# A change to a kernel

A Trainium2 kernel in raw Bass. Each change is traced through the code before it is run; then its result is given, and at the end why.

## The inputs

From the reference program:

~~~python
kernel_name = 'mk_conv_preact_d1_conv_nchw128_13a5b9'
~~~

The reference program's inputs, by name, type and shape:

~~~text
x: float32 [2, 128, 256, 256]
L0_conv_D: float32 [1, 128]
L0_conv_A_re0: float32 [128, 64]
L0_conv_A_im0: float32 [128, 64]
L0_conv_C_re0: float32 [2, 128, 64]
L0_conv_C_im0: float32 [2, 128, 64]
L0_conv_log_dt0: float32 [128]
L0_conv_A_re1: float32 [128, 64]
L0_conv_A_im1: float32 [128, 64]
L0_conv_C_re1: float32 [2, 128, 64]
L0_conv_C_im1: float32 [2, 128, 64]
L0_conv_log_dt1: float32 [128]
~~~

## The kernel

This version passes the check below. Parts that the changes do not touch are left out, as marked.

~~~python
import math
from contextlib import ExitStack
import concourse.bass as bass
from concourse import mybir
ALU = mybir.AluOpType
ACT = mybir.ActivationFunctionType
AX = mybir.AxisListType
F32 = mybir.dt.float32
F16 = mybir.dt.float16
I32 = mybir.dt.int32
BF16 = mybir.dt.bfloat16
P = 128
B, C, L = 2, 128, 256
N = 64
GC = 4
G = C // GC
UNITS = G * B
PAIRS = UNITS * 2
LOW, HIGH = 32, 8
ENT = LOW + HIGH
PART = 16
PARTS = C // PART
STRIPS = 4
SECOND = {"ang": (), "whole": (), "frac": (), "sine": (0, 0, 0), "expo": (1, 1, 2),
          "mod": (2, 3, 3), "prod": (4, 5, 5), "swap": 6, "a": (5, 6), "b": (7, 7), "sum": (8, 8),
          "mode": 10, "rows": 11, "high": 12, "low": 12, "y": 13, "ybc": 14}
LATER = {"ang": (1, 1, 2), "whole": (3, 3, 4), "frac": (3, 4, 5), "sine": (5, 6, 7), "expo": (5, 6, 7),
         "mod": (8, 9, 9), "prod": (10, 11, 12), "swap": 13, "a": (13, 14), "b": (15, 16), "sum": (18, 19),
         "mode": 21, "rows": 22, "high": 23, "low": 24, "y": 25, "ybc": 26}
THIRD_BEGINS = 4
PIECES = ((0, HIGH), (HIGH, HIGH + LOW // 2), (HIGH + LOW // 2, ENT))
U_SCALE = 64.0
T_SCALE = float(2 ** 15)
Z_SCALE = 2.0 ** -15
Y_SCALE = 1.0 / (U_SCALE * T_SCALE * Z_SCALE * T_SCALE)
GN_EPS = 1e-5
TINY = 1e-30
MAGIC = 1.5 * 2 ** 23
TWO_PI = 2.0 * math.pi
TP1 = 6.28125
TP2 = float(round((TWO_PI - TP1) * 2 ** 22) / 2 ** 22)
TP3 = TWO_PI - TP1 - TP2
LN2_HI = 0.693359375
LN2_LO = math.log(2.0) - LN2_HI
SPLIT_LEAD = 3
VAR_LEAD = 4
MEAN_LEAD = 8
STAT_LEAD = 12
ROW = GC * 2 * L
W_COLS = L + 2
def conv_block(nc, x, D, params, coefs, out):
    x_v = x.rearrange("b (g c) (p s) w -> b g p c (s w)", c=GC, s=2)
    out_v = out.rearrange("b (g c) (p s) w -> b g p c (s w)", c=GC, s=2)
    v_dram = nc.dram_tensor("v_rows", [C, 2, 2, 2 * L], F16, kind="Internal")
    ctx = ExitStack()
    with ctx:
        def sb(name, shape, dt=F32, where=ctx):
            return where.enter_context(nc.sbuf_tensor(name, shape, dt))
        def pb(name, shape, where=ctx):
            return where.enter_context(nc.psum_tensor(name, shape, F32))
        def sem(name):
            return ctx.enter_context(nc.semaphore(name))
        x_sb = sb("x_sb", [P, 8, GC, 2 * L])
        W = sb("W", [P, 2, GC * 4, W_COLS], F16)
        d_bc = sb("d_bc", [P, C])
        y_bc = sb("y_bc", [P, C])
        ones = sb("ones", [P, P])
        eps_gn = sb("eps_gn", [P, 1])
# ... lines 69 to 83 left out
        steps = sb("steps", [P, ENT + HIGH])
        ang = sb("ang", [P, 2, ENT * 2 * PART])
        osc = sb("osc", [P, 2, ENT * 2 * PART])
        g_a = sb("g_a", [P, 2, 2 * HIGH * 2 * PART])
# ... lines 88 to 99 left out
        gen = ExitStack()
        srcs = sb("srcs", [P, 14, 2, N], where=gen)
        a_in = sb("a_in", [P, 4 * N + 2], where=gen)
        c_in = sb("c_in", [P, 2, 2, 2, N], where=gen)
        dt = sb("dt", [P, 2], where=gen)
        dt_pow = sb("dt_pow", [P, 2], where=gen)
        th = sb("th", [P, 2, 2 * N], where=gen)
        tau = sb("tau", [P, 2, 2 * N], where=gen)
        turns = sb("turns", [P, 2, 2 * N], where=gen)
        em = sb("em", [P, 2 * N], where=gen)
        ep = sb("ep", [P, 2 * N], where=gen)
        sin1 = sb("sin1", [P, 2 * N], where=gen)
        sinh = sb("sinh", [P, 2 * N], where=gen)
        sinh2 = sb("sinh2", [P, 2 * N], where=gen)
        wk = sb("wk", [P, 3, 2 * N], where=gen)
        kw = sb("kw", [P, 12, 2 * N], where=gen)
        kc = sb("kc", [P, 4, 2, 2 * N], where=gen)
        xz = sb("xz", [P, 2 * N], where=gen)
        gen.close()
        t_sb = sb("t_sb", [P, 4, GC, 2 * L])
        a_re = a_in[:, 0:2 * N]
        a_im = a_in[:, 2 * N:4 * N]
        ldt = a_in[:, 4 * N:4 * N + 2]
        genp = ExitStack()
        p_turn = pb("p_turn", [P, 2, 512], where=genp)
        p_kturn = pb("p_kturn", [P, 2, 512], where=genp)
        genp.close()
        z_ps = pb("z_ps", [P, 2, 2, 512])
        genq = ExitStack()
        p_first = pb("p_first", [P, 2, 512], where=genq)
        genq.close()
        y_ps = pb("y_ps", [P, 2, 512])
        st_ps = pb("st_ps", [P, 512])
        gen_ps = pb("gen_ps", [P, 512])
# ... lines 134 to 159 left out
        g_expo = sem("exponents_ready")
        g_mod = sem("moduli_ready")
        g_tab = sem("tables_ready")
        g_swap = sem("exchanged_in_psum")
        g_ga = sem("g_a_ready")
        g_gb = sem("g_b_ready")
        g_sum = sem("g_ready")
        g_mode = sem("mode_sums_in_psum")
        g_row = sem("rows_in_sbuf")
        g_l1 = sem("row_scale_chain")
        g_vhi = sem("v_hi_ready")
        g_vlo = sem("v_lo_ready")
        g_vfirst = [sem(f"first_v_rows_stored_axis{a}") for a in range(2)]
        g_vout = sem("v_rows_stored")
        g_yps = sem("y_factor_in_psum")
        g_ybc = sem("y_factor_chain")
        x_loaded = [sem(f"x_loaded{i}") for i in range(8)]
        w_first = [sem(f"first_axis_loaded_pair{n}") for n in range(2)]
        w_second = [sem(f"second_axis_loaded_pair{n}") for n in range(2)]
        w_loaded = [sem(f"w_loaded{i}") for i in range(2)]
        stored = [sem(f"stored{i}") for i in range(4)]
        bn_done = sem("bn_done")
        agg_done = sem("agg_done")
        stat_ps = sem("partition_sums_in_psum")
        negm_done = sem("negm_done")
        dev_done = sem("dev_done")
        ve_done = sem("ve_done")
        rec_done = sem("inverse_root_ready")
        nw_done = sem("newton_chain")
        coef_done = sem("coef_done")
        u_done = sem("u_done")
        xh_done = sem("xh_done")
        xl_done = sem("xl_done")
        t_done = sem("t_done")
        s1_done = sem("first_product_done")
        zh_done = sem("zh_done")
        zl_done = sem("zl_done")
        s2_done = sem("second_product_done")
        y_done = sem("results_done")
        block = ctx.enter_context(nc.Block())
        def x_pair(n):
            c = 2 * (n % 2)
            return x_sb[:, n // 2 % 8, c:c + 2, :]
        def out_count(parts):
            return 16 * STRIPS * parts - 32 if parts else 0
        def mean_count(gg):
            return 2 * gg + 1 if gg < 3 else gg + 3
        def dev_count(gg):
            return 2 * gg + 2 if gg < 2 else gg + 4
        def table(buf, c, i):
            return flat(buf, c, i).rearrange("p (e a h) -> p e a h", a=2, h=PART)
        def flat(buf, c, i):
            lo, hi = PIECES[i]
            return buf[:, c % 2, lo * 2 * PART:hi * 2 * PART]
        def high(c):
            return table(osc, c, 0)
        def first_place(r):
            bank, k = (1, r - 6) if 6 <= r < 10 else (0, r if r < 6 else r - 4)
            return bank, PART * k
        def first_rows(rows):
            bank, col = first_place(rows.start)
            return p_first[:, bank, col:col + 2 * PART].rearrange("p (a h) -> p a h", a=2)
        def of_part(rows, c, e):
            of = turned[:, rows, PART * c:PART * c + PART] if c or rows.start >= 10 else first_rows(rows)
            return of.unsqueeze(1).to_broadcast([P, e, 2, PART])
        def per_entry(cols):
            return steps[:, cols].unsqueeze(2).unsqueeze(3).to_broadcast([P, cols.stop - cols.start, 2, PART])
        def angle_operands(c, i):
            lo, hi = PIECES[i]
            rows = slice(2, 4) if i == 0 else slice(0, 2)
            return of_part(rows, c, hi - lo), per_entry(slice(0, HIGH) if i == 0 else slice(lo - HIGH, hi - HIGH))
        def exponent_operands(c, i):
            lo, hi = PIECES[i]
            return of_part(slice(4, 6), c, hi - lo), per_entry(
                slice(LOW, LOW + HIGH) if i == 0 else slice(lo - HIGH, hi - HIGH))
        def factor(c, kind, k):
            r = 6 + 4 * kind + 2 * k
            return of_part(slice(r, r + 2), c, HIGH)
        def g_of(buf, c):
            return buf[:, c % 2, :].rearrange("p (k e a h) -> p k e a h", k=2, e=HIGH, a=2)
        swapped = gen_ps[:, 0:HIGH * 2 * PART].rearrange("p (e a h) -> p e a h", e=HIGH, a=2)
        def timetable(j):
            for c in range(1, PARTS):
                at, r = (SECOND, j) if c == 1 else (LATER, j - THIRD_BEGINS - PART * (c - 2))
                if 0 <= r <= at["ybc"]:
                    yield c, at, r
        def counted(steps_of, r):
            return [i for i, step in enumerate(steps_of) if step == r]
        mode_rows = gen_ps[:, :].rearrange("p (h m) -> p m h", m=2 * HIGH)
        @block.sync
        def _(sp):
            sp.dma_start(a_in[:, :], params).then_inc(s_par, 16)
            def load_x(U):
                sp.dma_start(x_sb[:, U % 8], x_v[U % 2, U // 2]).then_inc(x_loaded[U % 8], 16)
            def w_rows(g, first, last):
                return bass.AP(v_dram, (g * GC * 4 + first) * (2 * L),
                               [[2, P], [2 * L, last - first], [1, W_COLS]])
            def load_w(g):
                sp.dma_start(W[:, g % 2, :, :], w_rows(g, 0, GC * 4)).then_inc(w_loaded[g % 2], 16)
            def store_strip(c, q, done):
                ch = PART * c + PART // 2 * (q % 2)
                sp.dma_start(v_dram.ap()[ch:ch + PART // 2, q // 2].rearrange("h l m -> h (l m)"),
                             v16[32 * q:32 * q + PART // 2, :, :].rearrange("h l m -> h (l m)")).then_inc(done, 16)
            def store_rows(c):
                sp.wait_ge(g_vhi, 2 * c + 2)
                sp.wait_ge(g_vlo, 2 * c + 2)
                for q in range(STRIPS):
                    store_strip(c, q, g_vout)
            sp.dma_start(c_in[:, :, :, :, :].rearrange("p i c a n -> p (i c a n)"), coefs).then_inc(s_c, 16)
            load_x(0)
            load_x(1)
            sp.dma_start(d_bc[:, :], D.partition_broadcast(P)).then_inc(s_dbc, 16)
            for U in range(2, 8):
                load_x(U)
            sp.wait_ge(g_vhi, 2)
            sp.wait_ge(g_vlo, 2)
            for a in range(2):
                store_strip(0, 2 * a, g_vfirst[a])
            for a in range(2):
                store_strip(0, 2 * a + 1, g_vout)
            for a, loaded in ((0, w_first), (1, w_second)):
                sp.wait_ge(g_vfirst[a], 16)
                for n in range(2):
                    for i in range(2 * n, 2 * n + 2):
                        row = 4 * i + 2 * a
                        sp.dma_start(W[:, 0, row:row + 2, :], w_rows(0, row, row + 2)).then_inc(loaded[n], 16)
            sp.wait_ge(w_second[1], 32)
            load_w(1)
            for U in range(UNITS):
                if U + 8 < UNITS:
                    sp.wait_ge(u_done, 2 * U + 2)
                    sp.wait_ge(t_done, 2 * U + 2)
                    load_x(U + 8)
                if U:
                    sp.wait_ge(y_done, 4 * U)
                    sp.dma_start(out_v[(U - 1) % 2, (U - 1) // 2], t_sb[:, (U - 1) % 4, :, :]
                                 ).then_inc(stored[(U - 1) % 4], 16)
                if U == 6:
                    store_rows(1)
                if U % 8 == 6 and U > 6 and U // 8 + 1 < PARTS:
                    store_rows(U // 8 + 1)
                if U % 2 == 0 and U and U // 2 + 1 < G:
                    sp.wait_ge(s2_done, 4 * U)
                    if U % 8 == 6:
                        sp.wait_ge(g_vout, out_count(U // 8 + 2))
                    load_w(U // 2 + 1)
            for c in (0, 2):
                sp.wait_ge(y_done, 2 * PAIRS - 2 + c)
                sp.dma_start(out_v[1, G - 1, :, c:c + 2], t_sb[:, 3, c:c + 2, :]).then_inc(stored[3], 16)
            for v in range(4):
                sp.wait_ge(stored[v], 16 * (UNITS // 4) + (16 if v == 3 else 0))
        @block.gpsimd
        def _(pool):
            pool.memset(ident[:, :], 0.0).then_inc(s_const, 1)
            pool.memset(ones[:, :], 1.0 / P).then_inc(s_const, 1)
            pool.memset(eps_gn[:, :], GN_EPS).then_inc(s_const, 1)
            pool.memset(minus_half[:, :], -0.5).then_inc(s_const, 1)
            pool.iota(steps[:, 0:LOW], pattern=[[1, LOW]], base=0, channel_multiplier=0,
                      allow_small_or_imprecise_dtypes=True).then_inc(s_const, 1)
            pool.iota(steps[:, LOW:LOW + HIGH], pattern=[[LOW, HIGH]], base=0, channel_multiplier=0,
                      allow_small_or_imprecise_dtypes=True).then_inc(s_const, 1)
            pool.wait_ge(s_const, 6)
            pool.affine_select(out=ident[:, :], in_=ident[:, :], compare_op=ALU.not_equal, fill=1.0,
                               base=0, pattern=[[-1, P]], channel_multiplier=1).then_inc(s_const, 1)
            pool.wait_ge(s_const, 7)
            pool.tensor_copy(swap[:, 0:N], ident[:, N:P]).then_inc(s_const, 1)
            pool.tensor_copy(swap[:, N:P], ident[:, 0:N]).then_inc(s_const, 1)
            def tt(out, a, b, op):
                return pool.tensor_tensor(out, a, b, op)
            pool.wait_ge(s_sqr, 2)
            pool.tensor_tensor(kw[:, 2, :], kw[:, 0, :], kw[:, 1, :], ALU.add).then_inc(s_k, 1)
            pool.wait_ge(s_dbc, 16)
            pool.tensor_scalar(d_bc[:, :], d_bc[:, :], 1.0 / U_SCALE, None, ALU.mult).then_inc(s_dscaled, 1)
            pool.wait_ge(s_dscaled, 1)
            def newton(gg):
                q, k = gg % 2, gg % 4
                m, r = negm[:, q, :], u_coef[:, k, 0, :]
                d = d_bc[:, GC * gg:GC * gg + GC].unsqueeze(1).to_broadcast([P, 2, GC])
                def wide(col):
                    return col.unsqueeze(2).to_broadcast([P, 2, GC])
                pool.wait_ge(ve_done, gg + 1)
                pool.tensor_tensor(r0[:, q, :], ve[:, q, :], minus_half[:, :], ALU.pow).then_inc(rec_done, 1)
                pool.wait_ge(rec_done, gg + 1)
                pool.tensor_tensor(nw[:, q, 0:2], r0[:, q, :], r0[:, q, :], ALU.mult).then_inc(nw_done, 1)
                pool.wait_ge(nw_done, gg * 4 + 1)
                pool.tensor_tensor(nw[:, q, 2:4], nw[:, q, 0:2], ve[:, q, :], ALU.mult).then_inc(nw_done, 1)
                pool.wait_ge(nw_done, gg * 4 + 2)
                pool.tensor_scalar(nw[:, q, 4:6], nw[:, q, 2:4], -0.5 * U_SCALE, 1.5 * U_SCALE, ALU.mult, ALU.add
                                   ).then_inc(nw_done, 1)
                pool.wait_ge(nw_done, gg * 4 + 3)
                pool.tensor_tensor(r, nw[:, q, 4:6], r0[:, q, :], ALU.mult).then_inc(nw_done, 1)
                pool.wait_ge(nw_done, gg * 4 + 4)
                pool.tensor_tensor(u_coef[:, k, 1, :], r, m, ALU.mult).then_inc(coef_done, 1)
                pool.tensor_tensor(t_coef[:, k, 0, :, :], d, wide(r), ALU.mult).then_inc(coef_done, 1)
                pool.wait_ge(coef_done, gg * 4 + 2)
                pool.tensor_tensor(t_coef[:, k, 1, :, :], t_coef[:, k, 0, :, :], wide(m), ALU.mult).then_inc(coef_done, 1)
                pool.wait_ge(coef_done, gg * 4 + 3)
                pool.tensor_scalar(t_coef[:, k, 0, :, :], t_coef[:, k, 0, :, :], 1.0, None, ALU.add).then_inc(coef_done, 1)
            def low(n):
                if n >= PAIRS:
                    return
                pool.wait_ge(xh_done, n + 1)
                if n >= 4:
                    pool.wait_ge(s1_done, n - 3)
                pool.tensor_tensor(xl[:, n % 4], u_sb[:, n % 4], xh[:, n % 4], ALU.subtract).then_inc(xl_done, 1)
            def residual(n):
                if n >= PAIRS:
                    return
                U, kk, b = n // 2, n // 4 % 4, n // 2 % 2
                pool.wait_ge(coef_done, 4 * (n // 4) + 4)
                if U >= 4:
                    pool.wait_ge(stored[U % 4], 16 * (U // 4))
                for c in (2 * (n % 2), 2 * (n % 2) + 1):
                    ins = pool.tensor_scalar(t_sb[:, U % 4, c, :], x_sb[:, U % 8, c, :],
                                             t_coef[:, kk, 0, b, c:c + 1], t_coef[:, kk, 1, b, c:c + 1],
                                             ALU.mult, ALU.add)
                ins.then_inc(t_done, 1)
            def angles(c, i):
                pool.wait_ge(g_tab, 3 * c - 3)
                of, by = angle_operands(c, i)
                tt(table(ang, c, i), of, by, ALU.mult).then_inc(g_ang, 1)
            def exponents(c, i):
                pool.wait_ge(g_frac, 3 * c + i + 1)
                of, by = exponent_operands(c, i)
                tt(table(ang, c, i), of, by, ALU.mult).then_inc(g_expo, 1)
            def products(c, i):
                pool.wait_ge(g_mod, 3 * c + i + 1)
                pool.wait_ge(g_sine, 3 * c + i + 1)
                tt(flat(osc, c, i), flat(osc, c, i), flat(ang, c, i), ALU.mult).then_inc(g_tab, 1)
            def part_a(c, k):
                pool.wait_ge(g_tab, 3 * c + 1)
                pool.wait_ge(g_mode, c - 1)
                tt(g_of(g_a, c)[:, k], high(c), factor(c, 0, k), ALU.mult).then_inc(g_ga, 1)
            def part_sum(c, k):
                pool.wait_ge(g_gb, 2 * c + k + 1)
                pool.wait_ge(g_ga, 2 * c + k + 1)
                tt(g_of(g_a, c)[:, k], g_of(g_a, c)[:, k], g_of(g_b, c)[:, k], ALU.add).then_inc(g_sum, 1)
            def tables(j):
                for c, at, r in timetable(j):
                    for i in counted(at["prod"], r):
                        products(c, i)
                    for k in counted(at["a"], r):
                        part_a(c, k)
                    for k in counted(at["sum"], r):
                        part_sum(c, k)
                    for i in counted(at["ang"], r):
                        angles(c, i)
                    for i in counted(at["expo"], r):
                        exponents(c, i)
            newton(0)
            pool.wait_ge(s_turned, 2)
            for i in range(3):
                angles(1, i)
            pool.wait_ge(g_vlo, 2)
            low(0)
            low(1)
            pool.wait_ge(s_kturn, 1)
            residual(0)
            low(2)
            residual(1)
            residual(2)
            for j in range(PAIRS):
                if j == 1:
                    newton(1)
                if j and j % 4 == 0 and j // 4 + 1 < G:
                    newton(j // 4 + 1)
                low(j + SPLIT_LEAD)
# ... lines 427 to 429 left out
        def _(act):
            junk = u_sb[:, 3].rearrange("p c t q -> p (c t q)").bitcast(BF16)
            def unit_mean(U):
                act.wait_ge(x_loaded[U], 16)
                if U:
                    act.wait_ge(s_as, U + 2 * (U // 2))
                act.activation(junk, x_sb[:, U].rearrange("p c w -> p (c w)"), ACT.Copy, scale=1.0 / (GC * 2 * L),
                               accum_out=st[:, U // 2, 2 * (U % 2):2 * (U % 2) + 1]).then_inc(s_as, 1)
            def unit_squares(U):
                act.wait_ge(s_as, U + 2 + 2 * (U // 2))
                act.activation(junk, x_sb[:, U].rearrange("p c w -> p (c w)"), ACT.Square,
                               bias=negm[:, U // 2, U % 2:U % 2 + 1], accum_out=sq[:, U // 2, U % 2:U % 2 + 1]
                               ).then_inc(s_as, 1)
            def group_mean(gg):
                act.wait_ge(stat_ps, mean_count(gg))
                act.activation(negm[:, gg, :], st_ps[:, 8 * gg:8 * gg + 4].rearrange("p (u s) -> p u s", s=2)[:, :, 0],
                               ACT.Copy, scale=-1.0).then_inc(negm_done, 1)
                act.wait_ge(negm_done, gg + 1)
            def group_squares(gg):
                act.wait_ge(s_as, 4 * gg + 4)
                act.activation(st[:, 1 - gg, 4:6], sq[:, gg, :], ACT.Copy, scale=1.0 / (GC * 2 * L)).then_inc(dev_done, 4)
# ... lines 451 to 468 left out
            def sines(c, i):
                act.wait_ge(g_frac, 3 * c + i + 1)
                act.activation(flat(osc, c, i), flat(osc, c, i), ACT.Sin, bias=phase_2pi[:, 0:1],
                               scale=-TWO_PI).then_inc(g_sine, 1)
            def moduli(c, i):
                act.wait_ge(g_expo, 3 * c + i + 1)
                act.activation(flat(ang, c, i), flat(ang, c, i), ACT.Exp).then_inc(g_mod, 1)
            def variance(gg):
                q = gg % 2
                ps = 8 * ((gg + 1) % 2)
                act.wait_ge(stat_ps, dev_count(gg))
                act.activation(ve[:, q, :], st_ps[:, ps + 4:ps + 6], ACT.Identity, bias=eps_gn[:, 0:1]
                               ).then_inc(ve_done, 1)
# ... lines 482 to 494 left out
            def split(n):
                if n >= PAIRS:
                    return
                kk, b = n // 4 % 4, n // 2 % 2
# ... lines 499 to 509 left out
            def z_hi(n):
                if n >= PAIRS:
                    return
                act.wait_ge(s1_done, n + 1)
                if n >= 2:
                    act.wait_ge(s2_done, 2 * n - 2)
                act.activation(zh[:, n % 2], z_ps[:, n % 2].rearrange("p i (a r t) -> p (i a) t r", a=2, t=2)
                               [:, :, ::-1, ::-1], ACT.Copy, scale=Z_SCALE).then_inc(zh_done, 1)
            def tables(j):
                for c, at, r in timetable(j):
                    for i in counted(at["sine"], r):
                        sines(c, i)
                    for i in counted(at["mod"], r):
                        moduli(c, i)
            def turned_rows(first, last, src, done):
                act.activation(turned[:, first:last, PART:P], src[:, 0:(last - first) * P].rearrange(
                    "p (r h) -> p r h", h=P)[:, :, PART:P], ACT.Copy).then_inc(done, 1)
            def doubled(kind):
                act.wait_ge(s_ksrc, kind + 1)
                rows = slice(6 + 4 * kind, 10 + 4 * kind)
                act.activation(srcs[:, rows, 1, :], srcs[:, rows, 0, :], ACT.Copy, scale=1.0 if kind else -1.0
                               ).then_inc(s_kdup, 1)
            group_mean(0)
# ... lines 533 to 561 left out
            group_squares(1)
            for j in range(PAIRS):
                if j and j % 4 == 0 and j // 4 + 1 < G:
                    variance(j // 4 + 1)
                if j == 1:
                    z_hi(j + 1)
                    split(j + SPLIT_LEAD)
                else:
                    split(j + SPLIT_LEAD)
                    z_hi(j + 1)
                if j == 0:
                    variance(1)
                if j == 2:
                    deviation(2)
                if j and j % 4 == 0 and j // 4 + 2 < G:
                    deviation(j // 4 + 2)
                tables(j)
        @block.tensor
        def _(pe):
            def mean_sum(gg):
                q = gg % 2
                if gg < 2:
                    pe.wait_ge(s_as, 4 * gg + 2)
                else:
                    pe.wait_ge(agg_done, (gg - 1) * 2)
                if gg:
                    pe.wait_ge(ve_done, gg)
                out, src = (t.rearrange("p (u s) -> p u s", s=2)[:, :, 0:1 if gg < 2 else 2]
                            for t in (st_ps[:, 8 * q:8 * q + 4], st[:, q, 0:4]))
                pe.matmul(out, ones[:, :], src, start=True, stop=True).then_inc(stat_ps, 1)
            def dev_sum(gg):
                q = (gg + 1) % 2
                pe.wait_ge(dev_done, gg * 4 + 4)
                pe.matmul(st_ps[:, 8 * q + 4:8 * q + 6], ones[:, :], st[:, q, 4:6], start=True, stop=True
                          ).then_inc(stat_ps, 1)
            def both_sums(gg):
                q = gg % 2
                pe.wait_ge(agg_done, (gg - 1) * 2)
                pe.wait_ge(dev_done, gg * 4)
                pe.matmul(st_ps[:, 8 * q:8 * q + 6], ones[:, :], st[:, q, :], start=True, stop=True
                          ).then_inc(stat_ps, 1)
            def first_product(n):
                if n >= PAIRS:
                    return
                g = n // 4
                if n < 2:
                    pe.wait_ge(w_first[n], 32)
                elif n % 4 == 0:
                    pe.wait_ge(w_loaded[g % 2], 16 * ((g + 1) // 2))
                pe.wait_ge(xl_done, n + 1)
                if n >= 2:
                    pe.wait_ge(zl_done, n - 1)
                for i in range(2):
                    row = 4 * (2 * (n % 2) + i)
                    for t in range(2):
                        n_mm = 0
                        for s in range(2):
                            for u, half in ((xh, 0), (xh, 1), (xl, 0)):
                                ins = pe.matmul(z_ps[:, n % 2, i, L * t:L * t + L], u[:, n % 4, 2 * i + s, t, :],
                                                W[:, g % 2, row + half, s:s + L], start=n_mm == 0, stop=n_mm == 5)
                                n_mm += 1
                ins.then_inc(s1_done, 1)
            def second_product(n):
                w = n // 4 % 2
                if n < 2:
                    pe.wait_ge(w_second[n], 32)
                pe.wait_ge(zl_done, n + 1)
                for i in range(2):
                    row = 4 * (2 * (n % 2) + i) + 2
                    if n:
                        pe.wait_ge(y_done, 2 * n - 1 + i)
                    for s in range(2):
                        n_mm = 0
                        for t in range(2):
                            for z, half in ((zh, 0), (zh, 1), (zl, 0)):
                                ins = pe.matmul(y_ps[:, i, L * s:L * s + L], z[:, n % 2, 2 * i + t, s, :],
                                                W[:, w, row + half, t:t + L], start=n_mm == 0, stop=n_mm == 5)
                                n_mm += 1
                    ins.then_inc(s2_done, 1)
            def keep_clock_up(n):
                for _ in range(n):
                    pe.matmul(y_ps[:, 1, 0:2 * (P - PART)], ident[:, :], turned[:, 0:2, PART:P], start=True, stop=True)
            def keep_clock_up_first(n):
                for _ in range(n):
                    pe.matmul(p_kturn[:, 0, 0:P], ident[:, :], swap[:, :], start=True, stop=True)
            def exchange(c):
                pe.wait_ge(g_tab, 3 * c + 1)
                pe.wait_ge(g_ybc, 2 * c)
                pe.matmul(gen_ps[:, 0:HIGH * 2 * PART], swap[:, :], flat(osc, c, 0), start=True, stop=True
                          ).then_inc(g_swap, 1)
            def mode_sums(c):
                half = PART // 2
                low = osc[:, c % 2, HIGH * 2 * PART:].rearrange("p (e a h) -> p e a h", a=2, h=PART)
                pe.wait_ge(g_tab, 3 * c + 3)
                pe.wait_ge(g_sum, 2 * c + 2)
                for h in range(half):
                    for q in range(STRIPS):
                        hh = half * (q % 2) + h
                        ins = pe.matmul(gen_ps[32 * q:32 * q + 32, 2 * HIGH * h:2 * HIGH * h + 2 * HIGH],
                                        low[:, :, q // 2, hh], g_of(g_a, c)[:, :, :, q // 2, hh], start=True, stop=True)
                ins.then_inc(g_mode, 1)
            def y_factor(c):
                pe.wait_ge(g_l1, 4 * c + 4)
                pe.matmul(gen_ps[:, 0:2 * PART], ones[:, :], l1_diag[:, :], start=True, stop=True).then_inc(g_yps, 1)
            def tables(j):
                for c, at, r in timetable(j):
                    if r == at["swap"]:
                        exchange(c)
                    if r == at["mode"]:
                        mode_sums(c)
                    if r == at["y"]:
                        y_factor(c)
            def turn_first(r):
                bank, col = first_place(r)
                return pe.transpose(p_first[:, bank, col:col + PART],
                                    srcs[0:PART, r].rearrange("p d n -> p (d n)"), ident[0:PART, 0:PART])
            def turn(dst, r):
                return pe.transpose(dst, srcs[:, r].rearrange("p d n -> p (d n)"), ident[:, :])
            pe.wait_ge(s_const, 9)
            pe.wait_ge(s_tau, 1)
            for r in range(4):
                turn_first(r)
            pe.wait_ge(s_xz, 6)
            for r in range(4, 6):
                ins = turn_first(r)
            ins.then_inc(s_first, 1)
            for r in range(6):
                ins = turn(p_turn[:, r // 4, 128 * (r % 4):128 * (r % 4) + 128], r)
            ins.then_inc(s_turn, 1)
            mean_sum(0)
            dev_sum(0)
            keep_clock_up_first(4)
            pe.wait_ge(s_kdup, 1)
            for r in range(6, 10):
                ins = turn_first(r)
            ins.then_inc(s_first, 1)
            exchange(0)
            pe.wait_ge(s_kdup, 2)
            for r in range(10, 14):
                ins = turn_first(r)
            ins.then_inc(s_first, 1)
            mode_sums(0)
            mean_sum(1)
            for r in range(8):
                ins = turn(p_kturn[:, r // 4, 128 * (r % 4):128 * (r % 4) + 128], 6 + r)
            ins.then_inc(s_kturn, 1)
            y_factor(0)
            pe.wait_ge(s_turned, 2)
            keep_clock_up(6)
            first_product(0)
            for j in range(PAIRS):
                if j and j % 4 == 0 and j // 4 + 1 < G:
                    if j // 4 + 2 < G:
                        both_sums(j // 4 + 2)
                    else:
                        dev_sum(j // 4 + 1)
                first_product(j + 1)
                if j == 0:
                    dev_sum(1)
                tables(j)
                second_product(j)
                if j == 1:
                    mean_sum(2)
        @block.vector
        def _(dve):
            count = [0]
            def chain(ins):
                count[0] += 1
                ins.then_inc(s_v, 1)
                dve.wait_ge(s_v, count[0])
            def sums(n):
                if n >= PAIRS:
                    return
                U, q, u, c = n // 2, n // 4 % 2, n // 2 % 2, 2 * (n % 2)
                if c == 0:
                    dve.wait_ge(x_loaded[U % 8], 16 * (U // 8) + 16)
                for i in range(2):
                    dve.bn_stats(bst[:, q, u, c + i, :], x_sb[:, U % 8, c + i, :]).then_inc(bn_done, 1)
                if c == 2:
                    dve.wait_ge(bn_done, 2 * (n - 8) + 2)
                    dve.bn_aggr(st[:, q, 2 * u:2 * u + 2], bst[:, q, u].rearrange("p c s -> p (c s)")
                                ).then_inc(agg_done, 1)
            def z_lo(n):
                if n >= PAIRS:
                    return
                k = n % 2
                dve.wait_ge(zh_done, n + 1)
                z_v = z_ps[:, k].rearrange("p i (a r t) -> p (i a) t r", a=2, t=2)
                for s in range(2):
                    ins = dve.scalar_tensor_tensor(zl[:, k, :, s, :], z_v[:, :, 1 - s, ::-1], Z_SCALE,
                                                   zh[:, k, :, s, :], ALU.mult, ALU.subtract)
                ins.then_inc(zl_done, 1)
            def results(n):
                U, ch = n // 2, GC * (n // 4) + 2 * (n % 2)
                dve.wait_ge(t_done, n + 1)
                if n % PART == 0:
                    dve.wait_ge(g_ybc, 2 * (n // PART) + 2)
                for i in range(2):
                    t_v = t_sb[:, U % 4, 2 * (n % 2) + i, :].rearrange("p (s w) -> p s w", s=2)
                    y_v = y_ps[:, i, :].rearrange("p (s w) -> p s w", s=2)[:, :, ::-1]
                    dve.wait_ge(s2_done, 2 * n + i + 1)
                    dve.scalar_tensor_tensor(t_v, y_v, y_bc[:, ch + i:ch + i + 1], t_v,
                                             ALU.mult, ALU.add).then_inc(y_done, 1)
            def whole_turns(c, i):
                dve.wait_ge(g_ang, 3 * c + i + 1)
                if c:
                    dve.wait_ge(g_mode, c - 1)
                dve.tensor_scalar(flat(osc, c, i), flat(ang, c, i), phase[:, 0:1], MAGIC, ALU.add, ALU.add
                                  ).then_inc(g_whole, 1)
            def fractions(c, i):
                dve.wait_ge(g_whole, 3 * c + i + 1)
                dve.scalar_tensor_tensor(flat(osc, c, i), flat(osc, c, i), MAGIC, flat(ang, c, i),
                                         ALU.subtract, ALU.subtract).then_inc(g_frac, 1)
            def part_b(c, k):
                dve.wait_ge(g_swap, c + 1)
                dve.tensor_tensor(g_of(g_b, c)[:, k], swapped, factor(c, 1, k), ALU.mult).then_inc(g_gb, 1)
            def rows_out(c):
                dve.wait_ge(g_mode, c + 1)
                dve.wait_ge(g_vlo, 2 * c)
                dve.transpose(krow[:, :, :], mode_rows).then_inc(g_row, 1)
                dve.wait_ge(g_row, c + 1)
                dve.tensor_reduce(l1[:, :], krow[:, :, :], AX.XY, ALU.add, apply_absolute_value=True).then_inc(g_l1, 1)
            forward = krow[:, 0:HIGH, :].rearrange("p m b -> p (m b)")[:, ::-1]
            backward = krow[:, HIGH:, :].rearrange("p m b -> p (m b)")
# ... lines 786 to 799 left out
            def rows_low(c):
                for d, k in enumerate((forward, backward)):
                    dve.wait_ge(g_vhi, 2 * c + d + 1)
                    dve.scalar_tensor_tensor(v16[:, 1, L * d:L * d + L], k, rl1[:, 0:1], v16[:, 0, L * d:L * d + L],
                                             ALU.mult, ALU.subtract).then_inc(g_vlo, 1)
                dve.tensor_scalar(l1_diag[:, :].rearrange("p (q r) -> p q r", q=STRIPS),
                                  ident[:, :].rearrange("p (q r) -> p q r", q=STRIPS)[:, :, 0:PART // 2], l1[:, 0:1],
                                  None, ALU.mult).then_inc(g_l1, 1)
            def y_scales(c):
                both_axes = gen_ps[:, 0:2 * PART].rearrange("p (a e h) -> p a e h", a=2, e=2)
                half = y_half[:, :].rearrange("p (e h) -> p e h", e=2)
                dve.wait_ge(g_yps, c + 1)
                dve.tensor_scalar(half, both_axes[:, 0], Y_SCALE * (P * T_SCALE) ** 2, None, ALU.mult
                                  ).then_inc(g_ybc, 1)
                dve.wait_ge(g_ybc, 2 * c + 1)
                dve.tensor_tensor(y_bc[:, PART * c:PART * c + PART].rearrange("p (e h) -> p e h", e=2), half,
                                  both_axes[:, 1], ALU.mult).then_inc(g_ybc, 1)
            def tables(j):
                for c, at, r in timetable(j):
                    for k in counted(at["b"], r):
                        part_b(c, k)
                    if r == at["rows"]:
                        rows_out(c)
                    if r == at["high"]:
                        rows_high(c)
                    if r == at["low"]:
                        rows_low(c)
                    if r == at["ybc"]:
                        y_scales(c)
                    for i in counted(at["whole"], r):
                        whole_turns(c, i)
                    for i in counted(at["frac"], r):
                        fractions(c, i)
            w0, w1, w2 = (wk[:, i, :] for i in range(3))
# ... lines 834 to 838 left out
            def clamp(r, src):
                chain(dve.tensor_scalar(r, src, -87.0, 88.0, ALU.max, ALU.min))
            def exponent(k, r):
                chain(dve.tensor_scalar(k, r, 1.0 / math.log(2.0), MAGIC, ALU.mult, ALU.add))
                chain(dve.tensor_scalar(k, k, MAGIC, None, ALU.subtract))
            def remainder(k, r, part):
                chain(dve.scalar_tensor_tensor(r, k, -part, r, ALU.mult, ALU.add))
            def two_to(power, k):
                chain(dve.tensor_scalar(power.bitcast(I32), k, 127.0, float(2 ** 23), ALU.add, ALU.mult))
            def horner(res, r, f):
                if f == 5040.0:
                    ins = dve.tensor_scalar(res, r, 1.0 / f, None, ALU.mult)
                else:
                    ins = dve.scalar_tensor_tensor(res, res, 1.0 / f, r, ALU.add, ALU.mult)
                count[0] += 1
                ins.then_inc(s_v, 1)
            def horner_ready():
                dve.wait_ge(s_v, count[0])
# ... lines 857 to 863 left out
            for f in (5040.0, 720.0, 120.0, 24.0, 6.0, 2.0, 1.0):
                horner(dt[:, :], dr, f)
                horner_ready()
            dve.scalar_tensor_tensor(dt[:, :], dt[:, :], 1.0, dt_pow[:, :], ALU.add, ALU.mult).then_inc(s_dt, 1)
            dve.wait_ge(s_dt, 1)
            for a in range(2):
                cols = slice(a * N, a * N + N)
                dve.tensor_scalar(th[:, 0, cols], a_im[:, cols], dt[:, a:a + 1], None, ALU.mult)
                ins = dve.tensor_scalar(th[:, 1, cols], a_im[:, cols], dt[:, a:a + 1], float(LOW), ALU.mult, ALU.mult)
            chain(ins)
            chain(dve.tensor_scalar(turns[:, :, :], th[:, :, :], 1.0 / TWO_PI, MAGIC, ALU.mult, ALU.add))
# ... lines 875 to 881 left out
            def angles(i):
                of, by = angle_operands(0, i)
                dve.tensor_tensor(table(ang, 0, i), of, by, ALU.mult).then_inc(g_ang, 1)
            def exponents(i):
                of, by = exponent_operands(0, i)
                dve.wait_ge(g_frac, i + 1)
                dve.tensor_tensor(table(ang, 0, i), of, by, ALU.mult).then_inc(g_expo, 1)
            rden = kw[:, 3, :]
            b_re, b_im, e_re, e_im = (kw[:, i, :] for i in range(4, 8))
# ... lines 891 to 930 left out
            chain(dve.scalar_tensor_tensor(em[:, :], w2, -1.0, em[:, :], ALU.add, ALU.add))
            def both(row):
                return row.unsqueeze(1).to_broadcast([P, 2, 2 * N])
            dve.wait_ge(s_sin, 3)
# ... lines 935 to 949 left out
            part = [kc[:, i].rearrange("p c (a n) -> p (c a) n", a=2) for i in range(4)]
            dve.tensor_tensor(srcs[:, 6:10, 0, :], part[0], part[1], ALU.add).then_inc(s_ksrc, 1)
            chain(dve.tensor_tensor(kc[:, 3], c_im, both(f_re), ALU.mult))
            dve.tensor_tensor(srcs[:, 10:14, 0, :], part[2], part[3], ALU.subtract).then_inc(s_ksrc, 1)
            for i in range(3):
                dve.wait_ge(g_mod, i + 1)
                dve.tensor_tensor(flat(osc, 0, i), flat(osc, 0, i), flat(ang, 0, i), ALU.mult).then_inc(g_tab, 1)
            dve.wait_ge(s_first, 2)
            dve.wait_ge(g_tab, 1)
# ... lines 959 to 963 left out
            for k in range(2):
                dve.wait_ge(g_gb, k + 1)
                dve.tensor_tensor(g_of(g_a, 0)[:, k], g_of(g_a, 0)[:, k], g_of(g_b, 0)[:, k], ALU.add).then_inc(g_sum, 1)
            rows_out(0)
            rows_high(0)
# ... lines 969 to 983 left out
_INS = ["x", "L0_conv_D"]
_PARAMS = ["L0_conv_A_re0", "L0_conv_A_re1", "L0_conv_A_im0", "L0_conv_A_im1"]
def kernel(**inputs):
# ... lines 987 to 998 left out
    for name in _INS + ["params", "coefs"]:
        a = laid[name]
        arrays[f"in_{name}"] = a
        args.append(nc.dram_tensor(f"in_{name}", a.shape, mybir.dt.from_np(a.dtype), kind="ExternalInput").ap())
    out = nc.dram_tensor("out", (B, C, L, L), F32, kind="ExternalOutput").ap()
# ... lines 1004 to 1008 left out
~~~

## The check

Each version is built for the chip and then run in the instruction-level simulator with its race detector on. The run must end, and the outputs must be finite and agree with the reference within bounds. A version can fail by a data race, a semaphore race, a deadlock, NaN or inf, wrong values, a read of memory that it has not written, or a refusal by the build. The simulator fills memory that was never written with NaN and refuses most reads of bytes that still belong to an earlier tile.

## Change 1, to the kernel above

~~~diff
--- before.py
+++ after.py
@@ -28,6 +28,7 @@
          "mod": (8, 9, 9), "prod": (10, 11, 12), "swap": 13, "a": (13, 14), "b": (15, 16), "sum": (18, 19),
          "mode": 21, "rows": 22, "high": 23, "low": 24, "y": 25, "ybc": 26}
 THIRD_BEGINS = 4
+THIRD = {**LATER, "ang": (-4, -3, -3)}
 PIECES = ((0, HIGH), (HIGH, HIGH + LOW // 2), (HIGH + LOW // 2, ENT))
 U_SCALE = 64.0
 T_SCALE = float(2 ** 15)
@@ -174,7 +175,7 @@
         g_yps = sem("y_factor_in_psum")
         g_ybc = sem("y_factor_chain")
         x_loaded = [sem(f"x_loaded{i}") for i in range(8)]
-        w_first = [sem(f"first_axis_loaded_pair{n}") for n in range(2)]
+        w_first = [[sem(f"first_axis_loaded_pair{n}_channel{i}") for i in range(2)] for n in range(2)]
         w_second = [sem(f"second_axis_loaded_pair{n}") for n in range(2)]
         w_loaded = [sem(f"w_loaded{i}") for i in range(2)]
         stored = [sem(f"stored{i}") for i in range(4)]
@@ -195,13 +196,18 @@
         zh_done = sem("zh_done")
         zl_done = sem("zl_done")
         s2_done = sem("second_product_done")
+        s2_last = sem("last_second_product_done")
         y_done = sem("results_done")
+        y_last = sem("last_results_done")
         block = ctx.enter_context(nc.Block())
         def x_pair(n):
             c = 2 * (n % 2)
             return x_sb[:, n // 2 % 8, c:c + 2, :]
         def out_count(parts):
             return 16 * STRIPS * parts - 32 if parts else 0
+        def second_out(n, i, s):
+            where = z_ps[:, s, i] if n == PAIRS - 1 else y_ps[:, i]
+            return where[:, L * s:L * s + L]
         def mean_count(gg):
             return 2 * gg + 1 if gg < 3 else gg + 3
         def dev_count(gg):
@@ -240,8 +246,8 @@
         swapped = gen_ps[:, 0:HIGH * 2 * PART].rearrange("p (e a h) -> p e a h", e=HIGH, a=2)
         def timetable(j):
             for c in range(1, PARTS):
-                at, r = (SECOND, j) if c == 1 else (LATER, j - THIRD_BEGINS - PART * (c - 2))
-                if 0 <= r <= at["ybc"]:
+                at, r = (SECOND, j) if c == 1 else (THIRD if c == 2 else LATER, j - THIRD_BEGINS - PART * (c - 2))
+                if r <= at["ybc"]:
                     yield c, at, r
         def counted(steps_of, r):
             return [i for i, step in enumerate(steps_of) if step == r]
@@ -277,12 +283,13 @@
                 store_strip(0, 2 * a, g_vfirst[a])
             for a in range(2):
                 store_strip(0, 2 * a + 1, g_vout)
-            for a, loaded in ((0, w_first), (1, w_second)):
+            for a in range(2):
                 sp.wait_ge(g_vfirst[a], 16)
                 for n in range(2):
-                    for i in range(2 * n, 2 * n + 2):
-                        row = 4 * i + 2 * a
-                        sp.dma_start(W[:, 0, row:row + 2, :], w_rows(0, row, row + 2)).then_inc(loaded[n], 16)
+                    for i in range(2):
+                        row = 4 * (2 * n + i) + 2 * a
+                        sp.dma_start(W[:, 0, row:row + 2, :], w_rows(0, row, row + 2)
+                                     ).then_inc(w_second[n] if a else w_first[n][i], 16)
             sp.wait_ge(w_second[1], 32)
             load_w(1)
             for U in range(UNITS):
@@ -303,11 +310,13 @@
                     if U % 8 == 6:
                         sp.wait_ge(g_vout, out_count(U // 8 + 2))
                     load_w(U // 2 + 1)
-            for c in (0, 2):
-                sp.wait_ge(y_done, 2 * PAIRS - 2 + c)
-                sp.dma_start(out_v[1, G - 1, :, c:c + 2], t_sb[:, 3, c:c + 2, :]).then_inc(stored[3], 16)
+            sp.wait_ge(y_done, 2 * PAIRS - 2)
+            sp.dma_start(out_v[1, G - 1, :, 0:2], t_sb[:, 3, 0:2, :]).then_inc(stored[3], 16)
+            for i in range(2):
+                sp.wait_ge(y_last, 2 * i + 2)
+                sp.dma_start(out_v[1, G - 1, :, 2 + i], t_sb[:, 3, 2 + i, :]).then_inc(stored[3], 16)
             for v in range(4):
-                sp.wait_ge(stored[v], 16 * (UNITS // 4) + (16 if v == 3 else 0))
+                sp.wait_ge(stored[v], 16 * (UNITS // 4) + (32 if v == 3 else 0))
         @block.gpsimd
         def _(pool):
             pool.memset(ident[:, :], 0.0).then_inc(s_const, 1)
@@ -407,6 +416,7 @@
                     for i in counted(at["expo"], r):
                         exponents(c, i)
             newton(0)
+            pool.wait_ge(g_sum, 2)
             pool.wait_ge(s_turned, 2)
             for i in range(3):
                 angles(1, i)
@@ -604,15 +614,15 @@
                 if n >= PAIRS:
                     return
                 g = n // 4
-                if n < 2:
-                    pe.wait_ge(w_first[n], 32)
-                elif n % 4 == 0:
+                if n >= 2 and n % 4 == 0:
                     pe.wait_ge(w_loaded[g % 2], 16 * ((g + 1) // 2))
                 pe.wait_ge(xl_done, n + 1)
                 if n >= 2:
                     pe.wait_ge(zl_done, n - 1)
                 for i in range(2):
                     row = 4 * (2 * (n % 2) + i)
+                    if n < 2:
+                        pe.wait_ge(w_first[n][i], 16)
                     for t in range(2):
                         n_mm = 0
                         for s in range(2):
@@ -625,19 +635,23 @@
                 w = n // 4 % 2
                 if n < 2:
                     pe.wait_ge(w_second[n], 32)
+                last = n == PAIRS - 1
                 pe.wait_ge(zl_done, n + 1)
                 for i in range(2):
                     row = 4 * (2 * (n % 2) + i) + 2
-                    if n:
+                    if n and not last:
                         pe.wait_ge(y_done, 2 * n - 1 + i)
                     for s in range(2):
                         n_mm = 0
                         for t in range(2):
                             for z, half in ((zh, 0), (zh, 1), (zl, 0)):
-                                ins = pe.matmul(y_ps[:, i, L * s:L * s + L], z[:, n % 2, 2 * i + t, s, :],
+                                ins = pe.matmul(second_out(n, i, s), z[:, n % 2, 2 * i + t, s, :],
                                                 W[:, w, row + half, t:t + L], start=n_mm == 0, stop=n_mm == 5)
                                 n_mm += 1
-                    ins.then_inc(s2_done, 1)
+                        if last:
+                            ins.then_inc(s2_last, 1)
+                    if not last:
+                        ins.then_inc(s2_done, 1)
             def keep_clock_up(n):
                 for _ in range(n):
                     pe.matmul(y_ps[:, 1, 0:2 * (P - PART)], ident[:, :], turned[:, 0:2, PART:P], start=True, stop=True)
@@ -689,8 +703,9 @@
                 ins = turn(p_turn[:, r // 4, 128 * (r % 4):128 * (r % 4) + 128], r)
             ins.then_inc(s_turn, 1)
             mean_sum(0)
+            pe.wait_ge(g_mod, 2)
+            keep_clock_up_first(5)
             dev_sum(0)
-            keep_clock_up_first(4)
             pe.wait_ge(s_kdup, 1)
             for r in range(6, 10):
                 ins = turn_first(r)
@@ -701,13 +716,13 @@
                 ins = turn_first(r)
             ins.then_inc(s_first, 1)
             mode_sums(0)
-            mean_sum(1)
             for r in range(8):
                 ins = turn(p_kturn[:, r // 4, 128 * (r % 4):128 * (r % 4) + 128], 6 + r)
             ins.then_inc(s_kturn, 1)
+            mean_sum(1)
             y_factor(0)
             pe.wait_ge(s_turned, 2)
-            keep_clock_up(6)
+            keep_clock_up(5)
             first_product(0)
             for j in range(PAIRS):
                 if j and j % 4 == 0 and j // 4 + 1 < G:
@@ -756,6 +771,15 @@
                 dve.wait_ge(t_done, n + 1)
                 if n % PART == 0:
                     dve.wait_ge(g_ybc, 2 * (n // PART) + 2)
+                if n == PAIRS - 1:
+                    for i in range(2):
+                        for s in range(2):
+                            t_v = t_sb[:, U % 4, 2 * (n % 2) + i, L * s:L * s + L]
+                            y_v = second_out(n, i, s)[:, ::-1]
+                            dve.wait_ge(s2_last, 2 * i + s + 1)
+                            dve.scalar_tensor_tensor(t_v, y_v, y_bc[:, ch + i:ch + i + 1], t_v,
+                                                     ALU.mult, ALU.add).then_inc(y_last, 1)
+                    return
                 for i in range(2):
                     t_v = t_sb[:, U % 4, 2 * (n % 2) + i, :].rearrange("p (s w) -> p s w", s=2)
                     y_v = y_ps[:, i, :].rearrange("p (s w) -> p s w", s=2)[:, :, ::-1]
~~~

### Trace

1. Hunks in order.
- `THIRD` moves the angles of part 2 to r = -4, -3, -3 (buffer `ang`, semaphore `g_ang`).
- `w_first` becomes 2x2 semaphores.
- `s2_last`, `y_last` and `second_out` are new. For pair 127, `second_out` gives `z_ps[:, s, i]`.
- `timetable` drops the lower bound on r.
- SP loads the first `W` rows with one semaphore per channel, and the final stores are split in three (`stored[3]`).
- Pool gains `wait_ge(g_sum, 2)`.
- `first_product` waits per channel.
- `second_product` gets a last-pair path.
- PE gains `wait_ge(g_mod, 2)` and five warm-up matmuls before `dev_sum(0)`; `mean_sum(1)` moves behind the `s_kturn` transposes; six warm-ups become five.
- `results` gets a last-pair path.

2. Timetable. Does the missing lower bound fire anything extra? For c = 1, r = j, never negative. For c = 2, r = j - 4: at j = 0 r = -4 matches `ang[0]`, and at j = 1 r = -3 matches pieces 1 and 2. For c = 3, r = j - 20 also passes -4 and -3, at j = 16 and 17, but uses `LATER`, whose entries are all positive. The `==` tests on swap, mode, rows, high, low, y and ybc never match a negative r. Each angle piece of part 2 is therefore issued exactly once.

3. What does the early `angles(2, i)` overwrite? It writes `ang[:, 0]`, part 0's slot. It waits `g_tab >= 3`. Those three increments come from the vector engine's part-0 products, the last readers of that slot. Before them, `moduli(0, i)` is covered by `dve.wait_ge(g_mod, i + 1)`, and the reads by `whole_turns` and `fractions` by `g_whole` and `g_frac`. Part 1's exponents on Pool use slot 1. The source `turned[:, rows, 32:48]` is covered by `s_turned >= 2`, and `steps` by `s_const`.

4. Counts on `g_ang`: DVE makes 1 to 3, Pool's `angles(1, i)` 4 to 6, and part 2 now makes 7 to 9 at j = 0 and 1. `whole_turns(2, 0)` waits for 7 at j = 7, so the order of numbers is kept. `exponents(2, i)` rewrites the slot only after `g_frac >= 7 + i`. `angles(3, 0)` at j = 21 waits `g_tab >= 6`, as before.

5. First `W` loads. For a = 0, rows 4(2n+i) and the next are written under `w_first[n][i]`. `first_product(0)` reads rows 0, 1 (i = 0) and 4, 5 (i = 1); pair 1 reads 8, 9 and 12, 13. Each is preceded by its 16. Pair 2 reads rows pair 0 already waited for, and pair 4 takes `w_loaded[1] >= 16`. For a = 1, two DMAs each give `w_second[n]` = 32. One DMA per first-axis semaphore makes 16 a full completion.

6. Pair 127's output. Do the `z_ps` banks still hold data being read? Bank = 2s + i: (i, s) = (0,0) bank 0, (0,1) bank 2, (1,0) bank 1, (1,1) bank 3. Banks 0 and 1 held pair 126, banks 2 and 3 pair 127. PE waits `zl_done >= 128`. The last `z_lo` itself waited `zh_done >= 128`, so ScalarE's and VectorE's reads of both pairs are complete. First products 126 and 127 are earlier on PE. The dropped `y_done` wait guarded `y_ps`, which this pair does not touch.

7. Accumulation: each (i, s) group has six matmuls, start at 0 and stop at 5, into 256 columns of its own bank. The Trainium skill's PSUM page says a starting matmul clears the bits of its whole bank; no other group is open there. DVE reads bank 0 while PE fills bank 2, then bank 2 beside bank 1, then bank 1 beside bank 3, so no bank is shared.

8. Last results. DVE waits `s2_last` 1, 2, 3, 4 for (i, s) in PE's issue order. `y_v` is the 256 columns reversed, matching the old `[:, :, ::-1]` per s; `t_v` takes half `L*s`. Each instruction has one PSUM tensor input. `t_done >= 128` still stands above the branch.

9. Counts that lost increments. `s2_done` ends at 254. Its largest printed waits are 254 in `results(126)`, 252 in `z_hi(127)` and 240 on SP. `y_done` ends at 254: SP needs 252 at U = 63 and then 254; PE at pair 126 needs at most 252. Neither runs short.

10. Final stores. `y_last >= 2` covers both halves of channel 2, `>= 4` channel 3. Both sides are [128, 512]. `stored[3]`: units 3 to 59 give 15 x 16 = 240, plus three stores = 288, and the wait is 256 + 32 = 288. `residual(126)` has already seen 240 before the first tail store can be issued.

11. Pool's wait for `g_sum >= 2`. The two increments are DVE's part-0 sums. The printed path to them needs `g_mod`, `s_first`, `g_tab` and `g_gb`, none fed by Pool's later instructions. PE's `s_first` 2 lies behind `dev_sum(0)`, which precedes Pool's `newton(0)` too. No cycle shows.

12. PE's wait for `g_mod >= 2` ahead of `dev_sum(0)`. Part-0 moduli need `g_expo` from DVE's `exponents`, which need `g_frac` and PE's earlier `s_first` 1. Could ScalarE wait for `stat_ps >= 2` in `variance(0)` before `moduli(0, 1)`? That would be a cycle. ScalarE's order there is left out, so it cannot be settled from the printed lines, which show no cycle.

13. The warm-up matmuls write `p_kturn[:, 0, 0:P]`, bank 2. Transposes overwrite it later on the same engine, before `s_kturn` lets anyone read. `ident` and `swap` follow `s_const >= 9`. Dropping one later warm-up removes no wait.

14. `mean_sum(1)` after `s_kturn`. `stat_ps` order stays mean 0, dev 0, mean 1, dev 1, so `mean_count(1)` = 3 holds. The eight transposes gained no wait, so `mean_sum(1)` is not blocked newly. `residual(0)` overwrites the released generator buffers through `t_sb` on `s_kturn`; the transposes of `srcs` are still all before that increment, and `mean_sum(1)` reads only `st` and `ones`.

15. Weighing. Four more semaphores are a small growth, and no new SBUF or PSUM appears. The riskiest new access is pair 127 writing `z_ps`, closed by `pe.wait_ge(zl_done, n + 1)` with `dve.wait_ge(zh_done, n + 1)`. The residual doubt is the unseen ScalarE order in step 12, where a fault would be a deadlock. The forecast is a pass.

Verdict before the run: it passes the check (chance of passing: 86 in 100).

### Result

The version passed the check. It also gave the right result on a Trainium2 chip.

## Why change 1 passed

A near version failed with a data race:

~~~text
PsumBankConflict: PSUM bank conflict (core 0): DVE READ(z_ps) and the earlier PE WRITE(z_ps) both use PSUM bank 0, partitions 0-31, and nothing orders them: the earlier instruction is PE instruction #6477 and engine DVE is only synchronized with PE instructions through #6471.
Prior Instruction I-11040 :  PE Matmult out=[dt.float32@z_ps_set+256:[[2048, 128], [1, 256]]] in=[dt.float16@W_set+6709:[[8256, 128], [1, 256]], dt.float16@zl_set+1408:[[2048, 128], [1, 128]]] start_tensor_calc=False stop_tensor_calc=True tile_size=(128, 128) tile_position=(0, 0)  update:S[last_second_product_done]++1
[cut]
~~~

From that version to this one:

~~~diff
--- before.py
+++ after.py
@@ -206,6 +206,7 @@
         def out_count(parts):
             return 16 * STRIPS * parts - 32 if parts else 0
-        def second_out(n):
-            return z_ps[:, 1 - n % 2] if n == PAIRS - 1 else y_ps
+        def second_out(n, i, s):
+            where = z_ps[:, s, i] if n == PAIRS - 1 else y_ps[:, i]
+            return where[:, L * s:L * s + L]
         def mean_count(gg):
             return 2 * gg + 1 if gg < 3 else gg + 3
@@ -645,5 +646,5 @@
                         for t in range(2):
                             for z, half in ((zh, 0), (zh, 1), (zl, 0)):
-                                ins = pe.matmul(second_out(n)[:, i, L * s:L * s + L], z[:, n % 2, 2 * i + t, s, :],
+                                ins = pe.matmul(second_out(n, i, s), z[:, n % 2, 2 * i + t, s, :],
                                                 W[:, w, row + half, t:t + L], start=n_mm == 0, stop=n_mm == 5)
                                 n_mm += 1
@@ -775,5 +776,5 @@
                         for s in range(2):
                             t_v = t_sb[:, U % 4, 2 * (n % 2) + i, L * s:L * s + L]
-                            y_v = second_out(n)[:, i, L * s:L * s + L][:, ::-1]
+                            y_v = second_out(n, i, s)[:, ::-1]
                             dve.wait_ge(s2_last, 2 * i + s + 1)
                             dve.scalar_tensor_tensor(t_v, y_v, y_bc[:, ch + i:ch + i + 1], t_v,
~~~

The risky spot is the last pair, where the vector engine starts on one half while PE still computes the next. `dve.wait_ge(s2_last, 2 * i + s + 1)` orders the half being read and what PE did before it, not the next half.

In the near version, `second_out(127)` was `z_ps[:, 0]`, so both halves of channel `i` shared bank `i`. The message shows it. The earlier write is at `z_ps_set+256`, ends its group and increments `last_second_product_done`: this is bank 0's second half. It is PE #6477, while DVE is synchronized only through #6471. The difference is six, one group of six matmuls. The DVE instruction is cut; likely it is the read of the first half, released by the count of 1. Disjoint columns do not help: the PSUM page of the Trainium skill has two engines collide per bank and 32-partition quadrant, and the message applies the same rule.

`where = z_ps[:, s, i] if n == PAIRS - 1 else y_ps[:, i]` now puts the four halves, in PE's order, in banks 0, 2, 1 and 3. However far PE runs ahead, it never returns to a bank being read. Reusing all four is safe because `pe.wait_ge(zl_done, n + 1)` reaches 128, and `z_lo(127)` itself waited for `zh_done` at 128, so earlier readers have finished.

The trace in hindsight. The forecast was right. Steps 6 and 7 decided it: bank 2s + i gives 0, 2, 1, 3 in issue order, and `zl_done` at 128 closes the old reads. Step 7 describes PE one half ahead of the vector engine; its conclusion holds for any lead, since the four banks are distinct. The counts in steps 4, 9 and 10 recompute: 7 to 9 on `g_ang`, 254 on `s2_done` and `y_done`, 288 on `stored[3]`. Step 12 left open the order of `variance(0)` and `moduli(0, 1)` in left-out ScalarE lines, and step 11 rests partly on left-out vector lines; the run settles that neither added wait deadlocks.

To carry over. When a completion signal is split so that a reader starts on part of a matmul result, check that every part PE writes after it with no wait for that read lies in another PSUM bank or 32-partition quadrant, since disjoint columns of one bank and quadrant still collide.
